# A change to a kernel

A Trainium2 kernel in raw Bass. Each change is traced through the code before it is run; then its result is given, and at the end why.

## The inputs

The reference program's inputs, by name, type and shape:

~~~text
L0_attn_a_x: float32 [2, 1024, 128]
L0_attn_a_W_qk: float32 [128, 2048]
L0_attn_a_W_out: float32 [1024, 128]
L0_attn_b_W_in: float32 [128, 512]
L0_attn_b_b_in: float32 [512]
L0_attn_b_conv_w: float32 [256, 3]
L0_attn_b_conv_b: float32 [256]
L0_attn_b_W_dt: float32 [256, 64]
L0_attn_b_b_dt: float32 [64]
L0_attn_b_W_B: float32 [256, 64]
L0_attn_b_b_B: float32 [64]
L0_attn_b_W_C: float32 [256, 64]
L0_attn_b_b_C: float32 [64]
L0_attn_b_W_si: float32 [64, 256]
L0_attn_b_b_si: float32 [256]
L0_attn_b_D: float32 [256]
L0_attn_b_W_out: float32 [256, 128]
L0_attn_b_b_out: float32 [128]
L0_ffn_gate_w: float32 [128, 16]
L0_ffn_gate_b: float32 [16]
L0_ffn_shared_wg: float32 [128, 64]
L0_ffn_shared_wu: float32 [128, 64]
L0_ffn_shared_wd: float32 [64, 128]
L0_ffn_experts_wg: float32 [16, 128, 64]
L0_ffn_experts_wu: float32 [16, 128, 64]
L0_ffn_experts_wd: float32 [16, 64, 128]
~~~

## The kernel

This version passes the check below. Parts that the changes do not touch are left out, as marked.

~~~python
from contextlib import ExitStack
import concourse.bass as bass
from concourse import mybir
FP32 = mybir.dt.float32
F32R = mybir.dt.float32r
BF16 = mybir.dt.bfloat16
I32 = mybir.dt.int32
ALU = mybir.AluOpType
ACT = mybir.ActivationFunctionType
AX = mybir.AxisListType
P = 128
BATCH, SEQ, D = 2, 1024, 128
TOKENS = BATCH * SEQ
TILES = TOKENS // P
BANK = 512
GROUPS = TOKENS // BANK
PER = BANK // P
EPS = 1e-5
HEADS, DH = 16, 64
PAIRS = HEADS // 2
# ... lines 21 to 26 left out
def wait(eng, sem, value):
    if not isinstance(value, int) or value > 0:
        eng.wait_ge(sem, value)
def bcast(ap, n):
    return ap.unsqueeze(2).to_broadcast([ap.shape[0], ap.shape[1], n])
class Scope:
# ... lines 33 to 45 left out
    def sem(self, name):
        return self.stack.enter_context(self.nc.semaphore(f"{self.tag}_{name}"))
def row_statistics(dve, stats, moments, x, small, count, done):
    for t in range(x.shape[1]):
        last = dve.bn_stats(stats[:, t, :], x[:, t, :])
# ... lines 51 to 53 left out
        last = dve.bn_aggr(moments[:, t, :], stats[:, t, :])
    last.then_inc(done, 1)
    return count + 1
def scale_rows(dve, out, x, moments, rstd, done):
    for t in range(x.shape[1]):
        last = dve.tensor_scalar(out[:, t, :], x[:, t, :], moments[:, t, 0:1], rstd[:, t:t + 1], ALU.subtract, ALU.mult)
    last.then_inc(done, 1)
def layernorm_transposed(nc, s, k, load, banks, xn, sync_first, vector_first, gpsimd_work):
    EARLY = GROUPS // BATCH
# ... lines 63 to 67 left out
    x_loaded = [s.sem(f"x_loaded{n}") for n in range(GROUPS)]
    small, varied, rooted, normed = s.sem("small"), s.sem("varied"), s.sem("rooted"), s.sem("normed")
    inverted = s.sem("inverted")
    transposed, high, low = s.sem("transposed"), s.sem("high"), s.sem("low")
# ... lines 72 to 87 left out
        dve.wait_ge(high, n + 1)
        c = slice(n * BANK, (n + 1) * BANK)
        dve.tensor_tensor(k.xlo[:, c], tp[n % EARLY][:, :], k.xhi[:, c].bitcast(FP32), ALU.subtract).then_inc(low, 1)
# ... lines 91 to 97 stand in the diff
            gpsimd_work(pool)
        @block.vector
        def _(dve):
            count = [0]
            def statistics(n):
                dve.wait_ge(x_loaded[n], 16)
                count[0] = row_statistics(dve, grp(stats, n), grp(moments, n), grp(k.x, n), small, count[0], varied)
            def invert(n):
                dve.wait_ge(rooted, n + 1)
                dve.reciprocal(cols(rstd, n), cols(sd, n)).then_inc(inverted, 1)
            for n in range(EARLY):
                statistics(n)
# ... lines 110 to 112 left out
            for n in range(EARLY, GROUPS):
                statistics(n)
# ... lines 115 to 117 left out
            for n in range(EARLY, GROUPS):
                invert(n)
        @block.scalar
        def _(act):
            act.wait_ge(k.ident_made, 2)
            for n in range(GROUPS):
                act.wait_ge(varied, n + 1)
                act.activation(cols(sd, n), grp(moments, n)[:, :, 1], ACT.Sqrt, bias=k.eps[:, :]).then_inc(rooted, 1)
# ... lines 126 to 138 left out
UNITS = PAIRS * BATCH
# ... lines 140 to 144 left out
NMAX = len(MAX_FILLS)
# ... lines 146 to 156 left out
def ring_uses():
    uses = [("K", 0, 0), ("Q", 0, 0), ("T", 0, 0)] + [("M", 0, m) for m in range(NMAX)] + [("K", 1, 0)]
    for unit in range(UNITS):
        more = unit + 1 < UNITS
        for r, row in enumerate(ROUNDS):
            if r == 0 and more:
                uses.append(("T", unit + 1, 0))
            uses += [(what, unit if what == "S" else unit + 1, n) for what, n in row if what == "S" or more]
            if r == 0 and more:
# ... lines 166 to 173 stand in the diff
        def two(name, dt=F32R):
            return [s.sb(f"{name}{u}", [P, SEQ], dt) for u in range(2)]
        qh, ql, kh, kl, m_rows = two("qh"), two("ql"), two("kh"), two("kl"), two("m_rows")
# ... lines 177 to 179 left out
        k_t = k.room[:, 0:SEQ]
# ... lines 181 to 194 left out
        consts, cleared = s.sem("consts"), s.sem("cleared")
        w_loaded, w_split = s.sem("w_loaded"), s.sem("w_split")
        proj_ready, hi_done, kt_done = s.sem("proj_ready"), s.sem("hi_done"), s.sem("kt_done")
        k_low, q_low = s.sem("k_low"), s.sem("q_low")
        knat_ps_ready, knat_done = s.sem("knat_ps_ready"), s.sem("knat_done")
        max_ready, max_taken, row_max_done = s.sem("max_ready"), s.sem("max_taken"), s.sem("row_max_done")
# ... lines 201 to 206 stand in the diff
            return slice(DH * l, DH * l + DH)
        def dens(g, halves):
            return 4 * (2 * g + halves) - (2 * halves if g == UNITS - 1 else 0)
        def quarter(l, c):
            return slice(DH * l + DH // 2 * c, DH * l + DH // 2 * (c + 1))
        def pair(what, unit, n=0):
            return ring[number[(what, unit, n)] % 3]
        def pair_free(pe, what, unit, n=0):
            at = number[(what, unit, n)] - 3
            if at < 0:
                return
            before, u, m = uses[at]
            if before == "S":
                pe.wait_ge(exp_done, NSLOT * u + m + 1)
            if before == "M":
                pe.wait_ge(max_taken, NMAX * u + m + 1)
            if before == "K":
                pe.wait_ge(hi_done, 2 * u + 1)
            if before == "Q":
                pe.wait_ge(q_low, u + 1)
            if before == "T":
                pe.wait_ge(knat_done, u + 1)
# ... lines 229 to 236 left out
        def load_w(sp, p):
            wait(sp, w_split, 2 * p)
            sp.dma_start(w_raw[:, :, :], wq_view[:, :, p * P:(p + 1) * P]).then_inc(w_loaded, 16)
        def split_w(pool, p):
            pool.wait_ge(w_loaded, 16 * (p + 1))
            wait(pool, proj_ready, 4 * (p - 1))
# ... lines 243 to 268 left out
        room = k.attn_t[:, 0:TOKENS].rearrange("p (t d) -> p t d", t=TILES)
        norm_rest, turn_rest, high_rest, low_rest, x_low = layernorm_transposed(
            nc, s, k, load_x, [out_ps, misc], room,
            lambda sp: load_w(sp, 0), clear, set_up)
        with nc.Block() as block:
            @block.sync
            def _(sp):
                def spread(g, half):
                    n, w = 2 * g + half, BANK // 2
                    sp.wait_ge(inv_done, n + 1)
                    wait(sp, out_used, n - 1)
                    for l in range(2):
                        for c in range(2):
                            for d in range(2):
                                sp.dma_start(inv[half][quarter(l, d), c * w:(c + 1) * w], inv_q[half][quarter(l, c), :])\
                                  .then_inc(inv_spread[half], 16)
                load_w(sp, 1)
                for unit in range(UNITS):
                    if unit % 2 == 0 and unit // 2 + 2 < PAIRS:
                        load_w(sp, unit // 2 + 2)
                    if unit:
                        spread(unit - 1, 1)
                    if unit < UNITS - 1:
                        spread(unit, 0)
# ... lines 293 to 298 stand in the diff
                    pool.wait_ge(exp_done, NSLOT * unit + SUM_NEEDS[n] + 1)
                    if unit and n == 0:
                        pool.wait_ge(den_ready, dens(unit - 1, 1))
                    if unit and n == HALF_SUMS[0]:
                        pool.wait_ge(den_ready, dens(unit - 1, 2))
                    wait(pool, summed, NSUM * unit + n)
                    def add(a, b, left, right):
                        return pool.tensor_tensor(sums[:, :, a * P:b * P], left, right, ALU.add)
                    def more(a, b, slot, seg):
                        return add(a, b, sums[:, :, a * P:b * P], part(slot, seg, a, b))
                    if n == 0:
                        done = add(1, 4, part(0, 0, 1, 4), part(1, 0, 1, 4))
                    elif n == 1:
                        done = pool.tensor_copy(sums[:, :, 0:P], part(0, 0, 0, 1))
                    elif n == 2:
                        done = more(3, 4, 1, 1)
                    elif n == 3:
                        done = more(2, 4, 2, 0)
                    elif n == 4:
                        done = add(4, 8, part(3, 0, 4, 8), part(4, 0, 4, 8))
                    elif n == 5:
                        done = more(6, 8, 2, 1)
                    elif n == 6:
                        done = more(4, 8, 5, 0)
                    elif n == 7:
                        done = more(4, 8, 6, 0)
                    elif n == 8:
                        done = more(4, 8, 7, 0)
                    elif n == 9:
                        done = more(5, 8, 8, 0)
                    else:
                        done = more(7, 8, 8, 1)
                    done.then_inc(summed, 1)
# ... lines 332 to 339 left out
            def _(act):
# ... lines 341 to 358 left out
                def invert(g, half):
                    n = 2 * g + half
                    act.wait_ge(den_ready, dens(g, half + 1))
                    wait(act, inv_spread[half], SPREADS * 16 * g)
                    if g < UNITS - 1:
                        to, den = inv_q[half][:, :], misc[:, 0:BANK // 2]
                    else:
                        to, den = inv[half][:, :], misc[:, :]
                        wait(act, out_used, n - 1)
# ... lines 368 to 401 left out
            def _(dve):
# ... lines 403 to 421 left out
                def join_maxima(unit):
                    dve.wait_ge(max_taken, NMAX * (unit + 1))
                    wait(dve, rows_ps_ready, 2 * unit)
                    dve.reduce_max(row_max[:, :, 0:QT], half_max[:, :, :, :], AX.X).then_inc(row_max_done, 1)
# ... lines 426 to 430 left out
                def scale_out(g, half):
                    if g < UNITS - 1:
                        dve.wait_ge(inv_spread[half], SPREADS * 16 * (g + 1))
                    else:
                        dve.wait_ge(inv_done, 2 * g + half + 1)
                    dve.wait_ge(av_done, 2 * (NBURST * g + (NBURST if half else 1)))
                    at = (g // BATCH) * TOKENS + (g % BATCH) * SEQ + half * BANK
                    dve.tensor_tensor(k.attn_t[:, at:at + BANK], out_ps[:, :], inv[half][:, :], ALU.mult)\
                       .then_inc(out_used, 1)
# ... lines 440 to 447 left out
                for unit in range(UNITS):
                    more = unit + 1 < UNITS
                    for r, row in enumerate(ROUNDS):
                        if r == 0:
                            if unit == 0:
                                max_rows(0)
                            if unit:
                                scale_out(unit - 1, 0)
# ... lines 456 to 460 left out
                        if r == NBURST - 1:
                            if more:
                                join_maxima(unit + 1)
                            if unit:
                                scale_out(unit - 1, 1)
                            if more:
# ... lines 467 to 474 stand in the diff
                    p, a = unit // 2, int(what == "K")
                    pe.wait_ge(w_split, 2 * p + 2)
                    pair_free(pe, what, unit)
                    for half in range(2):
                        at = (unit % BATCH) * SEQ + half * BANK
                        c, out = slice(at, at + BANK), pair(what, unit)[:, half, :]
# ... lines 481 to 484 left out
                def turn_keys(unit):
                    pe.wait_ge(kt_done, unit + 1)
                    pair_free(pe, "T", unit)
                    for j in range(QT):
                        for l in range(2):
                            last = pe.transpose(pair("T", unit)[:, l, j * DH:(j + 1) * DH], k_t[rows(l), j * P:(j + 1) * P],
                                                k.ident[rows(l), rows(l)])
                    last.then_inc(knat_ps_ready, 1)
                def max_scores(unit, m):
                    u, out = unit % 2, pair("M", unit, m)
                    pe.wait_ge(hi_done, 2 * unit + 2)
                    pair_free(pe, "M", unit, m)
# ... lines 497 to 502 left out
                def turn_max(unit):
                    pe.wait_ge(row_max_done, unit + 1)
                    wait(pe, ln_done, 2 * unit - 1)
# ... lines 506 to 531 left out
                def outputs(g, r):
                    if r == 0:
                        pe.wait_ge(knat_done, g + 1)
                        wait(pe, out_used, 2 * g)
                    if r == 1:
                        pe.wait_ge(out_used, 2 * g + 1)
# ... lines 538 to 548 left out
                def denominators(g, half):
                    pe.wait_ge(summed, NSUM * g + HALF_SUMS[half])
                    if half:
                        pe.wait_ge(rows_done, min(g + 2, UNITS))
                    wait(pe, ln_done, 2 * g + half)
                    for l in range(2):
                        if g == UNITS - 1:
                            pe.matmul(misc[rows(l), :], ones[:, :], sums[:, l, half * BANK:(half + 1) * BANK],
                                      start=True, stop=True).then_inc(den_ready, 1)
                            continue
                        for c in range(2):
# ... lines 560 to 565 stand in the diff
                pe.wait_ge(consts, 11)
                pe.wait_ge(cleared, 4)
                for m in range(NMAX):
                    if m == NMAX // 2:
                        turn_rest(pe)
                    max_scores(0, m)
                pe.wait_ge(x_low, GROUPS)
                project(1, "K")
                for unit in range(UNITS + 1):
                    more = unit + 1 < UNITS
                    for r, row in enumerate(ROUNDS):
                        if r == 0 and unit < UNITS:
# ... lines 578 to 583 stand in the diff
                            continue
                        if r == 3:
                            denominators(unit, 0)
                        if r == 0 and more:
# ... lines 588 to 590 left out
                                scores(unit, n)
                            elif more:
                                max_scores(unit + 1, n)
                        if r == 0 and more:
# ... lines 595 to 600 stand in the diff
LAST = STEPS - 1
NSTEPS = STEPS * GROUPS
PREPARE = dict(statistics=-21, root=-17, norm=-14, residual=-13, turn=-12, high=-12,
               low=-12, logits=-10, sigmoid=-9, natural=-8, route1=-8, route2=-7, route3=-7, turn_w=-5, w_high=-5)
FINISH = dict(add_up=0, statistics=2, root=4, norm=5, turn=7, high=7, low=7)
# ... lines 606 to 610 left out
ORDER = ["source", "add_up", "sigmoid"] + [p for p in PREPARE if p != "sigmoid"]
def agenda(pieces, with_finish, tiles=False):
    found = []
    for n in range(GROUPS):
        for piece in pieces:
            if piece == "source":
                found += [(at, piece, n, t) for t, at in enumerate(SOURCE_TILES[n])] if tiles else \
                    [(SOURCE_ADDED[n], piece, n, 0)]
            if piece in PREPARE:
                at = PREPARE[piece] + STEPS * n
                if piece == "root" and n == 1:
                    at = PREPARE["sigmoid"]
                at = OWN.get(n, {}).get(piece, at)
                found.append((at, piece, n, "prepare"))
            if piece in FINISH and (with_finish and n + 1 < GROUPS or piece == "add_up"):
                at = FINISH_FIRST.get(piece, FINISH[piece]) if n == 0 else FINISH[piece]
                found.append((at + STEPS * (n + 1), piece, n, "finish"))
    return sorted(found, key=lambda f: (f[0], ORDER.index(f[1])))
class GroupNorm:
    def __init__(self, s, tag):
        self.xn = s.sb(f"{tag}_xn", [P, PER, D])
        self.stats, self.moments = s.sb(f"{tag}_stats", [P, PER, 6]), s.sb(f"{tag}_moments", [P, PER, 2])
        self.sd, self.rstd = [s.sb(f"{tag}_{n}", [P, PER]) for n in ("sd", "rstd")]
        self.bank = None
        self.small, self.varied, self.rooted, self.normed, self.turned, self.high, self.low = [
            s.sem(f"{tag}_{n}") for n in ("small", "varied", "rooted", "normed", "turned", "high", "low")]
    def statistics(self, dve, n, x):
        row_statistics(dve, self.stats, self.moments, x, self.small, 2 * n, self.varied)
    def norm(self, dve, n, x):
        dve.wait_ge(self.rooted, n + 1)
        rstd = self.rstd if self.bank is None else self.bank
        dve.reciprocal(rstd[:, :], self.sd[:, :]).then_inc(self.small, 1)
        dve.wait_ge(self.small, 2 * n + 2)
        wait(dve, self.turned, n)
        if self.bank is None:
            return scale_rows(dve, self.xn, x, self.moments, self.rstd, self.normed)
        for t in range(PER):
            last = dve.scalar_tensor_tensor(out=self.xn[:, t, :], in0=x[:, t, :], scalar=self.moments[:, t, 0:1],
                                            in1=self.bank[:, t:t + 1].to_broadcast([P, D]), op0=ALU.subtract, op1=ALU.mult)
        last.then_inc(self.normed, 1)
    def low_part(self, dve, n, lo, hi, bank):
        dve.wait_ge(self.high, n + 1)
        dve.tensor_tensor(lo, bank[:, :], hi.bitcast(FP32), ALU.subtract).then_inc(self.low, 1)
    def root(self, act, n, eps):
        act.wait_ge(self.varied, n + 1)
        act.activation(self.sd[:, :], self.moments[:, :, 1], ACT.Sqrt, bias=eps[:, :]).then_inc(self.rooted, 1)
    def high_part(self, act, n, hi, bank):
        act.wait_ge(self.turned, n + 1)
        act.activation(hi, bank[:, :], ACT.Copy).then_inc(self.high, 1)
    def turn(self, pe, n, bank, ident):
        pe.wait_ge(self.normed, n + 1)
# ... lines 662 to 668 stand in the diff
        gate = [s.sb(f"gate{r}", [P, BANK]) for r in range(BUFS)]
        prod = [s.sb(f"prod{r}", [P, BANK]) for r in range(BUFS)]
        hid = [s.sb(f"hid{r}", [P, BANK]) for r in range(BUFS)]
        wb = [s.sb(f"wb{r}", [P, BANK]) for r in range(SPREAD)]
        wb_loaded = [s.sem(f"wb_loaded{r}") for r in range(SPREAD)]
# ... lines 674 to 683 stand in the diff
            after.bank = own[:, PER:2 * PER]
        at = 2 * PER
        rec, at = own[:, at:at + PER], at + PER
# ... lines 687 to 694 left out
        logit_ready, scored, nat_ready, nat_read = [s.sem(n) for n in ("logit_ready", "scored", "nat_ready", "nat_read")]
        route_step, w_ready, wt_ready, wt_done, wt_stored = [
            s.sem(n) for n in ("route_step", "w_ready", "wt_ready", "wt_done", "wt_stored")]
        wt_far = nc.dram_tensor(f"{tag}_wt_far", [2, EXPERTS, BANK], FP32)
        if weights:
# ... lines 700 to 702 left out
            loaded, split, padded, low_split, iota_made = [
                s.sem(n) for n in ("loaded", "split", "padded", "low_split", "iota_made")]
        def grp(t, n):
            return t[:, n * PER:(n + 1) * PER, :]
# ... lines 707 to 714 stand in the diff
                while todo and todo[0][0] <= g:
                    emit(*todo.pop(0)[1:])
                if g == -1:
                    step(None)
            step(NSTEPS)
            for item in todo:
                emit(*item[1:])
        with nc.Block() as block:
            @block.tensor
            def _(pe):
# ... lines 725 to 730 left out
                def down(g):
                    n, st = divmod(g, STEPS)
                    pe.wait_ge(hid_ready, g + 1)
                    if st == 0:
                        wait(pe, acc_used, n)
# ... lines 736 to 740 left out
                def step(g):
                    if g is None:
                        pe.wait_ge(added, 3 - early)
                        if weights:
# ... lines 745 to 751 left out
                    if st == 0:
                        pe.wait_ge(before.low, n + 1)
                    if g == 1:
                        pe.wait_ge(added, GROUPS - early)
                    wait(pe, gated, g - RING + 1)
                    up(g_ps[r], f.wg_hi, f.wg_lo, st, n).then_inc(g_ready, 1)
                    wait(pe, hid_ready, g - RING + 1)
                    up(u_ps[r], f.wu_hi, f.wu_lo, st, n).then_inc(u_ready, 1)
                    if g == 0:
                        emit("logits", 1, "first")
                    if g > 1:
# ... lines 763 to 770 stand in the diff
                    elif piece == "turn" and kind == "prepare":
                        wait(pe, nat_read, n)
                        before.turn(pe, n, misc[0], k.ident)
                    elif piece == "turn":
                        if n == 0:
                            pe.wait_ge(before.low, GROUPS)
                        else:
                            pe.wait_ge(nat_read, GROUPS)
                            pe.wait_ge(after.low, n)
                        after.turn(pe, n, misc[0], k.ident)
                    elif piece == "logits" and (n != 1 or kind == "first"):
                        if n == 0 and weights:
                            pe.wait_ge(low_split, 1)
                        pe.wait_ge(before.low, n + 1)
                        wait(pe, wt_done, n)
# ... lines 786 to 790 left out
                    elif piece == "natural":
                        pe.wait_ge(scored, n + 1)
                        if next_norm:
                            wait(pe, after.low, n - 2)
# ... lines 795 to 798 left out
                    elif piece == "turn_w":
# ... lines 800 to 803 left out
                interleave(("source", "turn", "logits", "natural", "turn_w"), emit, step, tiles=True)
            @block.scalar
            def _(act):
                def step(g):
# ... lines 808 to 810 left out
                    wait(act, hid_ready, g - BUFS + 1)
                    act.activation(gate[g % BUFS][:, :], g_ps[g % RING][:, :], ACT.Silu).then_inc(gated, 1)
                def emit(piece, n, kind):
# ... lines 814 to 828 left out
                    elif piece == "sigmoid":
                        act.wait_ge(logit_ready, n + 1)
                        wait(act, nat_ready, n)
                        act.activation(score_t[:, :], misc[1][0:EXPERTS, :], ACT.Sigmoid, bias=f.gate_b[:, :])\
                           .then_inc(scored, 1)
                    elif piece == "w_high":
                        act.wait_ge(wt_ready, n + 1)
                        wait(act, wt_stored, 16 * n)
                        act.activation(f.wt[:, :], misc[1][0:EXPERTS, :], ACT.Copy).then_inc(wt_done, 1)
                        if ahead_of and n == 0:
                            ahead_of.split_high(act)
                interleave(("root", "high", "sigmoid", "w_high"), emit, step)
            @block.vector
            def _(dve):
                count = [0]
                def then(ins):
                    count[0] += 1
                    ins.then_inc(route_step, 1)
                    dve.wait_ge(route_step, count[0])
                def step(g):
# ... lines 849 to 857 left out
                    wait(dve, down_done, g - BUFS + 1)
                    left = prod[r] if st < LAST else gate[r]
                    dve.tensor_tensor(hid[r][:, :], left[:, :], u_ps[g % RING][:, :], ALU.mult).then_inc(hid_ready, 1)
                def emit(piece, n, kind):
# ... lines 862 to 875 stand in the diff
                    elif piece == "norm":
                        if norm is before:
                            wait(dve, summed, n)
                        norm.norm(dve, n, grp(k.x, n))
                    elif piece == "low":
                        norm.low_part(dve, n, k.xlo[:, cols(n)], k.xhi[:, cols(n)], misc[0])
                        if weights and n == 0 and norm is before:
# ... lines 883 to 885 left out
                    elif piece == "route1":
                        if weights and n == 0:
# ... lines 888 to 896 left out
                        dve.reduce_sum(den[:, :], top[:, :, 0:2], AX.X)
# ... lines 898 to 900 left out
                    elif piece == "route2":
# ... lines 902 to 907 left out
                    elif piece == "route3":
                        then(dve.tensor_tensor(parts[:, :, :, :], picked[:, :, :, :],
                                               share[:, :, :].unsqueeze(3).to_broadcast([P, 2, PER, EXPERTS]), ALU.mult))
                        wait(dve, wt_ready, n)
                        dve.reduce_sum(w[:, :, :], parts.rearrange("p r t e -> p t e r"), AX.X).then_inc(w_ready, 1)
# ... lines 913 to 917 left out
                    elif piece == "add_up":
                        dve.wait_ge(down_done, STEPS * (n + 1))
                        dve.wait_ge(summed, n + 1)
                        dve.tensor_tensor(grp(k.x, n), grp(k.xr, n),
                                          acc[:, :].rearrange("p (t d) -> p t d", t=PER), ALU.add).then_inc(acc_used, 1)
# ... lines 923 to 925 left out
            def _(pool):
# ... lines 927 to 934 left out
                def step(g):
# ... lines 936 to 938 left out
                    if st < LAST:
# ... lines 940 to 942 left out
                        wait(pool, hid_ready, g - BUFS + 1)
                        pool.tensor_tensor(prod[g % BUFS][:, :], gate[g % BUFS][:, :], wb[q % SPREAD][:, :], ALU.mult)\
                            .then_inc(weighted, 1)
                def emit(piece, n, kind):
                    wait(pool, summed, n)
                    pool.wait_ge(before.normed, n + 1)
                    pool.tensor_tensor(grp(k.xr, n), grp(k.x, n), before.xn[:, :, :], ALU.add).then_inc(summed, 1)
                    if ahead_of and n == 0:
                        ahead_of.scale_taps(pool)
                    if ahead_of and n == 1:
                        ahead_of.split_low(pool)
                interleave(("residual",), emit, step)
            if True:
                @block.sync
                def _(sp):
                    def spread(n, st):
                        q = LAST * n + st
                        wait(sp, weighted, q - SPREAD + 1)
                        for e in range(2):
# ... lines 962 to 969 stand in the diff
                        for n in ("wg", "wu"):
                            sp.dma_start(raw[n][:, 0:EXPERTS, :], weights[f"experts_{n}"].rearrange("e d i -> d e i"))\
                              .then_inc(loaded, 16)
                            sp.dma_start(raw[n][:, EXPERTS, :], weights[f"shared_{n}"]).then_inc(loaded, 16)
                        sp.dma_start(f.wd[:, 0:EXPERTS // 2, :],
                                     weights["experts_wd"].rearrange("(p e) i d -> (e i) p d", e=2)).then_inc(loaded, 16)
                        sp.dma_start(f.wd[0:INTER, EXPERTS // 2, :], weights["shared_wd"]).then_inc(loaded, 16)
                        if ahead_of:
                            ahead_of.load(sp)
                        sp.wait_ge(loaded, 16 * 8)
                    for n in range(GROUPS + 1):
                        if n < GROUPS:
# ... lines 982 to 986 left out
                        if n and store is not None:
                            sp.wait_ge(acc_used, n)
                            sp.dma_start(grp(store, n - 1), grp(k.x, n - 1)).then_inc(stored, 16)
                        for st in range(SPREAD, LAST if n < GROUPS else 0):
                            spread(n, st)
                    if store is not None:
                        sp.wait_ge(stored, 16 * GROUPS)
class StateSpaceWeights:
    def __init__(self, s, ins):
        KT = INNER // P
        self.ins, self.loaded, self.w_in_loaded = ins, s.sem("ssm_loaded"), s.sem("ssm_w_in_loaded")
        self.scaled, self.split = s.sem("ssm_scaled"), s.sem("ssm_split")
# ... lines 999 to 1008 left out
        self.w_out, self.b_out = s.sb("w_out", [P, KT, D]), s.sb("b_out", [P, D])
        self.count = 0
    def load(self, sp):
        def dma(dst, src):
            slow = src.ap[-1][0] != 1
            sp.dma_start(dst, src, allow_slow_non_contiguous=slow).then_inc(self.loaded, 16)
            self.count += 16
        def col(v):
            return v.rearrange("(c p) -> p c", p=P)
        ins = self.ins
        sp.dma_start(self.w_main[:, :], ins["W_in"][:, 0:INNER]).then_inc(self.w_in_loaded, 16)
        sp.dma_start(self.w_raw[:, TAPS, :], ins["W_in"][:, INNER:2 * INNER]).then_inc(self.w_in_loaded, 16)
        sp.dma_start(self.tap_row[:, :, :].rearrange("p c t -> p (c t)"),
                     ins["conv_w"].rearrange("c t -> (c t)").partition_broadcast(P)).then_inc(self.w_in_loaded, 16)
        dma(self.b_row[:, :], ins["b_in"][0:INNER].partition_broadcast(2))
        dma(self.b_in[:, :], col(ins["b_in"]))
        dma(self.conv_w[:, :, :], ins["conv_w"].rearrange("(c p) t -> p c t", p=P))
        dma(self.conv_b[:, :], col(ins["conv_b"]))
        dma(self.skip[:, :], col(ins["D"]))
        for n in ("dt", "B", "C"):
            dma(self.w_s[n][:, :, :], ins[f"W_{n}"].rearrange("(c p) n -> p c n", p=P))
            for b in range(BATCH):
                dma(self.b_s[n][b * STATE:(b + 1) * STATE, :], ins[f"b_{n}"].rearrange("(p a) -> p a", a=1))
        for b in range(BATCH):
            dma(self.w_si[b * STATE:(b + 1) * STATE, :], ins["W_si"])
        dma(self.b_si[:, :], col(ins["b_si"]))
        dma(self.w_out[:, :, :], ins["W_out"].rearrange("(c p) n -> p c n", p=P))
        dma(self.b_out[:, :], ins["b_out"].partition_broadcast(P))
        sp.wait_ge(self.loaded, self.count)
# ... lines 1038 to 1049 left out
SSM_USES = [("main", i) for i in range(SETS)] + [("gate", 0), ("gate", 1)] + \
# ... lines 1051 to 1054 left out
def state_space(nc, k, v, z, source, first):
    KT = INNER // P
    LATE = GROUPS - 1
    with Scope(nc, "ss") as s:
# ... lines 1059 to 1061 left out
        def room(n):
# ... lines 1063 to 1074 left out
        main_ready, main_sig, xs_done = s.sem("main_ready"), s.sem("main_sig"), s.sem("xs_done")
        gate_ready, gate_done = s.sem("gate_ready"), s.sem("gate_done")
        link, edged, summed_up = s.sem("link"), s.sem("edged"), s.sem("summed_up")
        ssm_ready, dt_done, skipped = s.sem("ssm_ready"), s.sem("dt_done"), s.sem("skipped")
        y_done, nat_ready = s.sem("y_done"), s.sem("nat_ready")
        varied, rooted, normed, yt_ready, yt_done = [
            s.sem(n) for n in ("varied", "rooted", "normed", "yt_ready", "yt_done")]
        out_ready, closed = s.sem("out_ready"), s.sem("closed")
        first_z, sourced, biased, added = s.sem("first_z"), s.sem("sourced"), s.sem("biased"), s.sem("added")
# ... lines 1084 to 1088 left out
        def bank_free(pe, what, i):
# ... lines 1090 to 1093 left out
            if at >= 0:
                before, j = SSM_USES[at]
                pe.wait_ge({"main": xs_done, "gate": gate_done, "out": closed}[before], j + 1)
# ... lines 1097 to 1104 left out
        def half(h):
# ... lines 1106 to 1109 left out
        with nc.Block() as block:
            @block.gpsimd
            def _(pool):
# ... lines 1113 to 1115 left out
                pool.tensor_tensor(k.x[:, :, :], k.x[:, :, :], each, ALU.add).then_inc(biased, 1)
                for i in range(2 * SETS):
                    h, b, c = tile(i)
                    pool.wait_ge(xs_done, i + 1)
                    pool.tensor_scalar(z[c][:, tokens(b, h)], xs[c][:, tokens(b, h)], v.skip[:, c:c + 1],
                                       b_si[:, c:c + 1], ALU.mult, ALU.add).then_inc(skipped, 1)
# ... lines 1122 to 1127 left out
            def _(pe):
# ... lines 1129 to 1198 left out
                def first_source():
# ... lines 1200 to 1203 left out
                    last.then_inc(sourced, 1)
# ... lines 1205 to 1229 left out
            def _(act):
                def use_main(i):
# ... lines 1232 to 1235 left out
                    wait(act, xs_done, i - 1)
# ... lines 1237 to 1247 left out
                def root(h):
                    act.preload_act_table_set("sqrt_and_others")
                    act.wait_ge(varied, h + 1)
                    act.activation(sd[:, h, :], moments[:, h, :, 1], ACT.Sqrt, bias=k.eps[:, :]).then_inc(rooted, 1)
                    act.preload_act_table_set("sigmoid_and_others")
                def copy(h):
                    act.wait_ge(yt_ready, h + 1)
                    act.activation(yt[:, half(h)], turn_ps[:, :], ACT.Copy).then_inc(yt_done, 1)
# ... lines 1256 to 1284 left out
            def _(dve):
                count = [0]
                def then(ins):
                    count[0] += 1
                    ins.then_inc(link, 1)
                    dve.wait_ge(link, count[0])
                def edges():
                    taps = v.tap_row[0:2, :, :]
                    dve.scalar_tensor_tensor(out=v.edge[:, :], in0=taps[:, :, 1], scalar=k.ident[0:2, 0:1],
                                             in1=taps[:, :, 0], op0=ALU.mult, op1=ALU.add).then_inc(edged, 1)
# ... lines 1295 to 1297 left out
                def biases():
                    w = v.conv_w
                    dve.tensor_tensor(v.bias[:, :], w[:, :, 0], w[:, :, 1], ALU.add).then_inc(summed_up, 1)
                    dve.wait_ge(summed_up, 1)
                    dve.tensor_tensor(v.bias[:, :], v.bias[:, :], w[:, :, 2], ALU.add).then_inc(summed_up, 1)
# ... lines 1303 to 1305 left out
                    dve.tensor_tensor(v.bias[:, :], v.bias[:, :], v.conv_b[:, :], ALU.add).then_inc(summed_up, 1)
                    dve.wait_ge(summed_up, 4)
                def silu(i):
                    h, b, c = tile(i)
                    dve.wait_ge(main_sig, i + 1)
                    dve.scalar_tensor_tensor(out=xs[c][:, tokens(b, h)], in0=bank("main", i)[:, :], scalar=v.bias[:, c:c + 1],
                                             in1=sig[i % 2], op0=ALU.add, op1=ALU.mult).then_inc(xs_done, 1)
                def scan(h):
# ... lines 1314 to 1319 left out
                    first = 0.0 if h == 0 else state[:, BANK - 1:BANK]
                    then(dve.tensor_tensor_scan(state[:, r], decay[:, r], drive[:, r], first, ALU.mult, ALU.add))
                    dve.wait_ge(ssm_ready, 3 * h + 3)
                    dve.scalar_tensor_tensor(out=y[:, r], in0=st_ps[2][:, :], scalar=b_s["C"][:, :],
                                             in1=state[:, r], op0=ALU.add, op1=ALU.mult).then_inc(y_done, 1)
                natural = turn_ps[:, :].rearrange("p (t s) -> p t s", s=STATE)
                def statistics(h):
                    dve.wait_ge(nat_ready, h + 1)
                    count[0] = row_statistics(dve, stats[:, h, :, :], moments[:, h, :, :], natural, link, count[0], varied)
                def norm(h):
                    dve.wait_ge(varied, h + 1)
                    then(dve.tensor_tensor(y_c[:, h, :, :], natural, bcast(moments[:, h, :, 0], STATE), ALU.subtract))
                    dve.wait_ge(rooted, h + 1)
# ... lines 1333 to 1372 left out
                dve.wait_ge(sourced, 1)
                dve.wait_ge(biased, 1)
                dve.tensor_tensor(first_x, first_x, st_ps[0][:, :].rearrange("p (t d) -> p t d", t=PER), ALU.add)\
                   .then_inc(added, 1)
                dve.wait_ge(added, 1)
                first.statistics(dve, 0, first_x)
# ... lines 1379 to 1386 left out
def hybrid_block_kernel(nc, ins, out):
    x_view = ins["attn_a_x"].rearrange("b (t p) d -> p (b t) d", p=P)
    out_view = out.rearrange("b (t p) d -> p (b t) d", p=P)
    def pick(prefix):
        return {n[len(prefix):]: a for n, a in ins.items() if n.startswith(prefix)}
    with Scope(nc, "all") as s:
        k = Box()
        k.x = s.sb("x", [P, TILES, D])
        k.xhi = s.sb("xhi", [P, TOKENS], F32R)
        k.xlo = s.sb("xlo", [P, TOKENS], F32R)
        k.ident = s.sb("ident", [P, P])
        k.eps = s.sb("eps", [P, 1])
        k.ident_made = ident_made = s.sem("ident_made")
        with nc.Block() as block:
            @block.gpsimd
            def _(pool):
                pool.memset(k.eps[:, :], EPS).then_inc(ident_made, 1)
                pool.memset(k.ident[:, :], 0.0).then_inc(ident_made, 1)
# ... lines 1405 to 1414 stand in the diff
            w_out_loaded = a1.sem("w_out_loaded")
# ... lines 1416 to 1425 stand in the diff
    shape = [P, EXPERTS + 2, INTER]
    f.wg_hi, f.wg_lo = r.sb("wg_hi", shape, F32R), r.sb("wg_lo", shape, F32R)
    f.wu_hi, f.wu_lo = r.sb("wu_hi", shape, F32R), r.sb("wu_lo", shape, F32R)
    f.wd = r.sb("wd", [P, STEPS, D])
    f.gate_hi, f.gate_lo = r.sb("gate_hi", [P, EXPERTS], F32R), r.sb("gate_lo", [P, EXPERTS], F32R)
    f.gate_b = r.sb("gate_b", [EXPERTS, 1])
    f.wt = r.sb("wt", [EXPERTS, BANK])
# ... lines 1433 to 1446 stand in the diff
            for c in range(KT):
                last = pe.matmul(out, z[c][:, tile * P:(tile + 1) * P], ssm.w_out[:, c, :],
                                 start=(c == 0), stop=(c == KT - 1))
# ... lines 1450 to 1456 stand in the diff
    from concourse.bass_utils import run_bass_kernel_spmd
    nc = bacc.Bacc("TRN2", target_bir_lowering=False, num_devices=1)
    arrays, ins = {}, {}
    for name, a in inputs.items():
        a = np.ascontiguousarray(a)
        arrays[f"in_{name}"] = a
        ins[name[len("L0_"):]] = nc.dram_tensor(f"in_{name}", a.shape, mybir.dt.from_np(a.dtype),
                                                kind="ExternalInput").ap()
    out = nc.dram_tensor("out", (BATCH, SEQ, D), FP32, kind="ExternalOutput").ap()
    hybrid_block_kernel(nc, ins, out)
    result = run_bass_kernel_spmd(nc, [arrays], core_ids=[0])
    return result.results[0]["out"]
~~~

## The check

Each version is built for the chip and then run in the instruction-level simulator with its race detector on. The run must end, and the outputs must be finite and agree with the reference within bounds. A version can fail by a data race, a semaphore race, a deadlock, NaN or inf, wrong values, a read of memory that it has not written, or a refusal by the build. The simulator fills memory that was never written with NaN and refuses most reads of bytes that still belong to an earlier tile. The race detector takes semaphore waits and drains, with what follows from them, as order. Queue order serves between TensorE's matmuls and transposes, except in the row-tile case below; on another engine it does not order a compute instruction's write after an earlier compute instruction's read, whatever the distance. It also counts as data races, when nothing orders them, two engines on one PSUM bank and 32-partition quadrant, reads included; two matmuls from different row tiles of one tiling mode into one bank and quadrant; and two Pool instructions in which different Q7 cores both read or both write the same 16 partitions, the cores being counted from each operand's start partition. A wait on an engine's compute instruction covers its earlier compute instructions. Most reads of SBUF or PSUM bytes last written under another tensor's name are refused, padding included.

## Change 1, to the kernel above

~~~diff
--- before.py
+++ after.py
@@ -91,7 +91,8 @@
     with nc.Block() as block:
         @block.sync
         def _(sp):
-            load(sp, x_loaded)
+            for n in range(GROUPS):
+                load(sp, n, x_loaded[n])
             sync_first(sp)
         @block.gpsimd
         def _(pool):
@@ -166,8 +167,8 @@
                 uses.append(("Q", unit + 1, 0))
             if r == NBURST - 1 and unit + 2 < UNITS:
                 uses.append(("K", unit + 2, 0))
-    return uses
-def attention(nc, k, w_qk, load_x, load_w_out):
+    return uses + [("X", UNITS, 0)]
+def attention(nc, k, w_qk, load_x, load_w_out, early, early_ready, first):
     uses = ring_uses()
     number = {use: i for i, use in enumerate(uses)}
     with Scope(nc, "at") as s:
@@ -201,6 +202,8 @@
         rows_ps_ready, rows_done = s.sem("rows_ps_ready"), s.sem("rows_done")
         scores_ready, exp_done, av_done, summed = s.sem("scores_ready"), s.sem("exp_done"), s.sem("av_done"), s.sem("summed_up")
         den_ready, ln_done, inv_done, out_used = s.sem("den_ready"), s.sem("ln_done"), s.sem("inv_done"), s.sem("out_used")
+        x_again = [s.sem(f"x_again{n}") for n in range(GROUPS)]
+        sourced, added = s.sem("sourced"), s.sem("added")
         inv_spread = [s.sem(f"inv_spread{h}") for h in range(2)]
         wq_view = w_qk.rearrange("d (a c) -> d a c", a=2)
         def rows(l):
@@ -293,6 +296,12 @@
                 sp.wait_ge(knat_ps_ready, UNITS)
                 sp.wait_ge(k_low, UNITS)
                 load_w_out(sp)
+                for half in range(2):
+                    sp.wait_ge(den_ready, dens(UNITS - 1, half + 1))
+                    for n in (half, half + 2):
+                        load_x(sp, n, x_again[n])
+                for n in range(GROUPS):
+                    sp.wait_ge(x_again[n], 16)
             @block.gpsimd
             def _(pool):
                 def add_up(unit, n):
@@ -467,8 +476,18 @@
                                 max_rows(unit + 1)
                             if unit + 2 < UNITS:
                                 keys_low(dve, unit + 2)
-                for half in range(2):
-                    scale_out(UNITS - 1, half)
+                def add_early(n):
+                    dve.wait_ge(sourced, n + 1)
+                    dve.wait_ge(x_again[n], 16)
+                    x = k.x[:, n * PER:(n + 1) * PER, :]
+                    dve.tensor_tensor(x, x, pair("X", UNITS)[:, n, :].rearrange("p (t d) -> p t d", t=PER), ALU.add)\
+                       .then_inc(added, 1)
+                scale_out(UNITS - 1, 0)
+                add_early(0)
+                dve.wait_ge(added, 1)
+                first.statistics(dve, 0, k.x[:, 0:PER, :])
+                scale_out(UNITS - 1, 1)
+                add_early(1)
             @block.tensor
             def _(pe):
                 def project(unit, what):
@@ -560,6 +579,15 @@
                             at = half * BANK + c * BANK // 2
                             pe.matmul(misc[quarter(l, c), 0:BANK // 2], ones[:, 0:DH // 2], sums[:, l, at:at + BANK // 2],
                                       start=True, stop=True).then_inc(den_ready, 1)
+                def early_tiles(a, b):
+                    if a == 0:
+                        early_ready(pe)
+                        pe.wait_ge(out_used, 2 * (UNITS - 1))
+                        pair_free(pe, "X", UNITS)
+                    for t in range(a, b):
+                        last = early(pe, t, pair("X", UNITS)[:, t // PER, t % PER * P:(t % PER + 1) * P])
+                        if t % PER == PER - 1:
+                            last.then_inc(sourced, 1)
                 project(0, "K")
                 project(0, "Q")
                 turn_keys(0)
@@ -578,6 +606,8 @@
                             turn_max(unit)
                         if unit:
                             outputs(unit - 1, r)
+                        if unit == UNITS and r < 2:
+                            early_tiles(2 * r, 2 * r + 2)
                         if r == 1 and unit:
                             denominators(unit - 1, 1)
                         if unit == UNITS:
@@ -595,6 +625,7 @@
                             project(unit + 1, "Q")
                         if r == NBURST - 1 and unit + 2 < UNITS:
                             project(unit + 2, "K")
+                early_tiles(PER, 2 * PER)
 RING = 2
 BUFS = 3
 SPREAD = 4
@@ -662,7 +693,7 @@
         for t in range(PER):
             last = pe.transpose(bank[:, t * P:(t + 1) * P], self.xn[:, t, :], ident[:, :])
         last.then_inc(self.turned, 1)
-def mixture(nc, tag, k, f, source, source_ready=None, load_x=None, weights=None, next_norm=False, store=None, ahead_of=None, first=None):
+def mixture(nc, tag, k, f, source, first, early=1, rooted=True, weights=None, next_norm=False, store=None, ahead_of=None):
     with Scope(nc, tag) as s:
         g_ps, u_ps, acc, misc = s.ps("g", RING), s.ps("u", RING), s.ps("acc"), s.ps("misc", 2)
         src_ps = [g_ps[0], g_ps[1], u_ps[0], u_ps[1]]
@@ -674,10 +705,8 @@
         g_ready, u_ready = s.sem("g_ready"), s.sem("u_ready")
         gated, weighted = s.sem("gated"), s.sem("weighted")
         hid_ready, down_done, acc_used, stored = s.sem("hid_ready"), s.sem("down_done"), s.sem("acc_used"), s.sem("stored")
-        x_loaded = [s.sem(f"x_loaded{n}") for n in range(GROUPS if load_x else 0)]
         sourced, added, summed = s.sem("sourced"), s.sem("added"), s.sem("summed")
-        before, after = first or GroupNorm(s, "before"), GroupNorm(s, "after") if next_norm else None
-        early = 1 if first else 0
+        before, after = first, GroupNorm(s, "after") if next_norm else None
         own = s.ps("own")
         before.bank = own[:, 0:PER]
         if next_norm:
@@ -707,8 +736,9 @@
         def cols(n):
             return slice(n * BANK, (n + 1) * BANK)
         def interleave(pieces, emit, step, tiles=False):
-            todo = [item for item in agenda(pieces, next_norm, tiles)
-                    if item[2] >= early or item[1] not in ("source", "statistics", "root")]
+            def done(piece, n):
+                return piece == "source" and n < early or n == 0 and (piece == "statistics" or piece == "root" and rooted)
+            todo = [item for item in agenda(pieces, next_norm, tiles) if not done(item[1], item[2])]
             for g in range(-1, NSTEPS):
                 if g >= 0:
                     step(g)
@@ -763,8 +793,6 @@
                         down(g - 2)
                 def emit(piece, n, kind):
                     if piece == "source":
-                        if source_ready and n == 0 and kind == 0:
-                            source_ready(pe)
                         last = source(pe, n * PER + kind, src_ps[n][:, kind * P:(kind + 1) * P])
                         if kind == PER - 1:
                             last.then_inc(sourced, 1)
@@ -862,14 +890,12 @@
                     norm = before if kind == "prepare" else after
                     if piece == "source":
                         dve.wait_ge(sourced, n + 1 - early)
-                        if load_x:
-                            dve.wait_ge(x_loaded[n], 16)
                         dve.tensor_tensor(grp(k.x, n), grp(k.x, n),
                                           src_ps[n][:, :].rearrange("p (t d) -> p t d", t=PER), ALU.add)\
                            .then_inc(added, 1)
                     elif piece == "statistics":
                         if norm is before:
-                            dve.wait_ge(added, n + 1 - early)
+                            wait(dve, added, n + 1 - early)
                         else:
                             dve.wait_ge(acc_used, n + 1)
                         norm.statistics(dve, n, grp(k.x, n))
@@ -962,8 +988,6 @@
                             sp.dma_start(wb[q % SPREAD][e * INTER:(e + 1) * INTER, :],
                                          wt_far[n % 2, 2 * st + e, :].partition_broadcast(INTER))\
                               .then_inc(wb_loaded[q % SPREAD], 16)
-                    if load_x:
-                        load_x(sp, x_loaded)
                     if weights:
                         sp.dma_start(gate_raw[:, :], weights["gate_w"]).then_inc(loaded, 16)
                         sp.dma_start(f.gate_b[:, :], weights["gate_b"].rearrange("(e a) -> e a", a=1)).then_inc(loaded, 16)
@@ -1405,10 +1429,8 @@
                 pool.wait_ge(ident_made, 2)
                 pool.affine_select(out=k.ident[:, :], in_=k.ident[:, :], compare_op=ALU.not_equal, fill=1.0,
                                    base=0, pattern=[[-1, P]], channel_multiplier=1)
-        def load_x(sp, sems):
-            for n in range(GROUPS):
-                sp.dma_start(k.x[:, n * PER:(n + 1) * PER, :], x_view[:, n * PER:(n + 1) * PER, :])\
-                  .then_inc(sems[n], 16)
+        def load_x(sp, n, sem):
+            sp.dma_start(k.x[:, n * PER:(n + 1) * PER, :], x_view[:, n * PER:(n + 1) * PER, :]).then_inc(sem, 16)
         with Scope(nc, "a1") as a1:
             k.attn_t = a1.sb("attn_t", [P, PAIRS * BATCH * SEQ])
             k.room = a1.sb("room", [P, PAIRS * D])
@@ -1416,10 +1438,18 @@
             def load_w_out(sp):
                 sp.dma_start(k.room[:, :].rearrange("r (p n) -> r p n", p=PAIRS),
                              ins["attn_a_W_out"].rearrange("(p r) n -> r p n", r=P)).then_inc(w_out_loaded, 16)
-            attention(nc, k, ins["attn_a_W_qk"], load_x, load_w_out)
+            w_out = k.room[:, :].rearrange("r (p n) -> r p n", p=PAIRS)
+            def attention_out(pe, tile, out):
+                for p in range(PAIRS):
+                    last = pe.matmul(out, k.attn_t[:, p * TOKENS + tile * P:p * TOKENS + (tile + 1) * P], w_out[:, p, :],
+                                     start=(p == 0), stop=(p == PAIRS - 1))
+                return last
+            k.first = GroupNorm(a1, "first")
+            attention(nc, k, ins["attn_a_W_qk"], load_x, load_w_out, attention_out,
+                      lambda pe: pe.wait_ge(w_out_loaded, 16), k.first)
             with Scope(nc, "rest") as r:
-                rest(nc, k, r, ins, pick, load_x, w_out_loaded, out_view)
-def rest(nc, k, r, ins, pick, load_x, w_out_loaded, out_view):
+                rest(nc, k, r, ins, pick, attention_out, out_view)
+def rest(nc, k, r, ins, pick, attention_out, out_view):
     KT = INNER // P
     k.xr = r.sb("xr", [P, TILES, D])
     f = Box()
@@ -1433,14 +1463,8 @@
     f.iota = r.sb("iota", [P, PER, EXPERTS])
     ssm = StateSpaceWeights(r, pick("attn_b_"))
     with Scope(nc, "m1w"):
-        w_out = k.room[:, :].rearrange("r (p n) -> r p n", p=PAIRS)
-        def attention_out(pe, tile, out):
-            for p in range(PAIRS):
-                last = pe.matmul(out, k.attn_t[:, p * TOKENS + tile * P:p * TOKENS + (tile + 1) * P], w_out[:, p, :],
-                                 start=(p == 0), stop=(p == PAIRS - 1))
-            return last
-        mixture(nc, "m1", k, f, attention_out, source_ready=lambda pe: pe.wait_ge(w_out_loaded, 16), load_x=load_x,
-                weights=pick("ffn_"), next_norm=True, ahead_of=ssm)
+        mixture(nc, "m1", k, f, attention_out, k.first, early=2, rooted=False, weights=pick("ffn_"), next_norm=True,
+                ahead_of=ssm)
     with Scope(nc, "m2w") as w:
         z = [w.sb(f"z{c}", [P, TOKENS]) for c in range(KT)]
         def ssm_out(pe, tile, out):
@@ -1450,7 +1474,7 @@
             return last
         first = GroupNorm(w, "first")
         state_space(nc, k, ssm, z, ssm_out, first)
-        mixture(nc, "m2", k, f, ssm_out, store=out_view, first=first)
+        mixture(nc, "m2", k, f, ssm_out, first, store=out_view)
 def kernel(**inputs):
     import numpy as np
     import concourse.bacc as bacc
~~~

### Trace

1. The diff, hunk by hunk.
 - `load(sp, n, x_loaded[n])`: the first x loads, one call per group, same semaphores.
 - `ring_uses` gains a last use `("X", UNITS, 0)`. `attention` gains `early, early_ready, first`.
 - New semaphores `x_again0..3`, `sourced`, `added`.
 - SP reloads `k.x` groups at the tail of attention, gated by `den_ready`.
 - DVE tail: `add_early(0)`, `first.statistics`, `add_early(1)` around the last `scale_out` calls.
 - PE: `early_tiles` writes tiles 0 to 7 of the output projection into the X pair.
 - `mixture` signature: `first, early=1, rooted=True`. The x load semaphores go. `before = first`.
 - `interleave`: a new filter `done(piece, n)`.
 - PE drops `source_ready`. DVE drops the x wait, and the statistics wait becomes `wait(...)`. SP drops `load_x`.
 - Kernel level: `load_x` takes n, `attention_out` moves up, `k.first = GroupNorm(a1, "first")`, m1 runs with `early=2, rooted=False`, m2 passes `first`.

2. First loads. Four DMAs go to groups 0..3, each adding 16 to `x_loaded[n]`. `statistics(n)` waits `x_loaded[n]` at 16. The new loop makes the same four increments.

3. Ring slot of X. Which use held it before? `pair_free` looks at `uses[number - 3]`. In unit 15 `more` is false, so only "S" uses are appended and the one three back is an S. The branch `pe.wait_ge(exp_done, NSLOT * u + m + 1)` waits for ACT's reading of those two banks. The two newer S uses hold the other two pairs. X writes only its own pair, so no bank is shared with a live reader.

4. Are the attention outputs complete for tiles 0..7? These tiles are tokens 0..1023, batch 0, thus even units 0..14. PE waits `out_used` at 2 * 15 = 30, which DVE reaches with `scale_out(14, 1)` in unit 15. Unit 15 writes p = 7, tokens 1024..2047, which these tiles never read. `w_out` is covered by `early_ready`, a wait for 16 on `w_out_loaded`, and SP issues that load before its new `den_ready` waits. Each tile closes its group at p = 7 before the next `start` in the same bank, so cleared written-bits harm no open sum.

5. Reload of `k.x`. The halves `(half, half + 2)` fit `sums[:, l, half*BANK:...]` laid over x, group 2l + half; the aliasing lines are left out. `den_ready` counts 8 for each of units 0..14, 120 in all, then 2 per half. `dens(15,1)` = 4*31 - 2 = 122 and `dens(15,2)` = 128 - 4 = 124. Both counts are reachable. PE waited on `summed` before those matmuls, so the Pool writes are ordered too. Pool sums from n = 4 on touch only blocks 4..8, the second half, consistent with the early reload of the first.

6. Tail order, looking for a cycle. PE in unit 16, r = 0: outputs, tiles 0 and 1. DVE `scale_out(15,0)` needs `inv_done` 31 and the r = 0 outputs, and gives `out_used` 31. PE at r = 1 waits 31, then runs tiles 2 and 3, giving `sourced` 1, then `denominators(15,1)`, den 124. DVE `add_early(0)` needs `sourced` 1 and `x_again[0]`, issued after den 122. `scale_out(15,1)` needs `inv_done` 32, after den 124. The final tiles 4..7 give `sourced` 2, and `x_again[1]` follows 124. No cycle appears. DVE reads X bank 0 while PE fills bank 1, which are different banks.

7. `first.statistics` waits `added` 1 before it reads x. It leaves `small` 1 and `varied` 1. In m1, ACT's root for n = 0 waits `varied` 1, met already; `rooted=False` keeps that root. Semaphore names differ by scope, "a1" against "m2w". Attention grows by about 2.2 KiB per partition; the total cannot be formed from the printed lines.

8. m1 counts with early = 2. DVE adds groups 2 and 3 with `sourced` 1 and 2, giving `added` 1 and 2. Prepare statistics: n = 1 waits 0 (skipped; the data was finished in attention), n = 2 waits 1, n = 3 waits 2. PE waits `3 - early` = 1 before the first step and `GROUPS - early` = 2 at g = 1. These agree with `src_ps[2]` = `u_ps[0]` and `src_ps[3]` = `u_ps[1]`.

9. The filter. What does `done` drop in m1? It returns true for `n == 0 and (piece == "statistics" or ...)`. It receives `item[1], item[2]`, piece and n, but not the kind in `item[3]`. The agenda for m1 has `next_norm=True`, so `with_finish` is true, and FINISH holds `statistics=2`. Items `(at, "statistics", n, "finish")` therefore exist for n = 0, 1, 2. The n = 0 finish item matches `done` just as the prepare item does. Both are removed.

10. Was this harmless in the old filter? In m1 `early` was 0, so `item[2] >= early` kept everything. In m2 `next_norm` is false and no finish statistics exist. Only the new m1 combines the filter with the finish pieces.

11. Following it. The only increment of `after.varied` is in `row_statistics` through `after.statistics`. It now runs for n = 1 and 2 only, so it ends at 2. ACT still emits the finish roots: `root` is kept since `rooted` is False. `after.root` for n = 0, 1, 2 waits `varied` at 1, 2, 3. The wait for 3 is never met, whatever times FINISH_FIRST gives.

12. It sticks sooner if the finish norm of n = 0 precedes the statistics of n = 1 on DVE, as the default offsets give (5 + STEPS against 2 + 2*STEPS, for STEPS above 3; SPREAD = 4 and `range(SPREAD, LAST)` suggest so). DVE sits in `dve.wait_ge(self.rooted, n + 1)` for `after`; ACT sits in `act.wait_ge(self.varied, n + 1)`, whose increment lies behind DVE's wait. Each waits on the other. PE, Pool and SP then stall as well.

13. m2 with early = 1, rooted True: source, statistics and root of n = 0 are dropped, as before, and no finish pieces exist there. That call is unharmed but never reached.

14. Weighing. Attention's new tail holds up in its waits and banks on the printed lines; unseen aliasing and space leave a small residue. The missing finish statistics of group 0 in m1 is certain on every schedule: `after.varied` reaches 2 where 3 is awaited. The forecast is a hang in the first mixture, with ACT waiting on `after.varied` and DVE on `after.rooted`.

Verdict before the run: it deadlocks (chance of passing: 3 in 100).

### Result

The version deadlocked.

~~~text
DeadlockException: Deadlock detected!
simulate(): machine quiescent with 41 timeline(s) still parked — deadlock:
  core 0 I-7474: parked on SemWait { wait: SyncWait { sync_type: semaphore, id: 163, ant_name: Some("m1_gated"), wait_mode: sem_ge_imm, wait_value: Some(15), wait_reg: None }, receive_overhead_ns: 29 }
  core 0 I-7861: parked on SemWait { wait: SyncWait { sync_type: semaphore, id: 173, ant_name: Some("m1_after_varied"), wait_mode: sem_ge_imm, wait_value: Some(1), wait_reg: None }, receive_overhead_ns: 8 }
~~~

## Trying a fix

Step 9 found it: `done` also drops the finish statistics of group 0. `m1_after_varied` awaited at 1 is ACT's first `after.root`; `m1_gated` at 15 matches PE's `g - RING + 1` at g = 16, behind stalled ACT. The filter must see the kind.

~~~diff
--- before.py
+++ after.py
@@ -737,7 +737,9 @@
             return slice(n * BANK, (n + 1) * BANK)
         def interleave(pieces, emit, step, tiles=False):
-            def done(piece, n):
-                return piece == "source" and n < early or n == 0 and (piece == "statistics" or piece == "root" and rooted)
-            todo = [item for item in agenda(pieces, next_norm, tiles) if not done(item[1], item[2])]
+            def done(piece, n, kind):
+                if piece == "source":
+                    return n < early
+                return n == 0 and kind == "prepare" and (piece == "statistics" or piece == "root" and rooted)
+            todo = [item for item in agenda(pieces, next_norm, tiles) if not done(*item[1:])]
             for g in range(-1, NSTEPS):
                 if g >= 0:
~~~

The finish statistics of group 0 return, so `after.varied` reaches 3 and `after.small` again matches `2 * n + 2`. The prepare statistics stay dropped, and source items are still judged by group alone. No count or space is added. The run already got through attention into the first mixture. What remains is a race or wrong value that the deadlock hid, perhaps in the reload of `k.x` or left-out lines; a pass is likely. Chance of passing: 88 in 100.

The patched version passed the check.

The pass confirms that the dropped item was the fault and that nothing it hid trips the check; the patched version was not run on a chip. It does not confirm that PE held the wait for 15, since the message names no engine. The patch cures the fault: the missing statistics run again. It gives up no overlap and no part of the change, and the printed code shows no other place to mend.

## Why change 1 failed

The rule is in the code: a wait needs an increment that can still be reached, and a filter over `agenda` has to tell work done elsewhere from work that only shares its piece name and group. A chip would hang as well. Before the change m1 had `early = 0`, which kept every item, and m2, the call that did filter, has no finish statistics.

The trace in hindsight. The forecast of the trace was right; step 9 decided it by noticing that the kind in `item[3]` is not passed.

Step 14 is false in "`after.varied` reaches 2 where 3 is awaited": the run stopped at the first finish root, with the count at 0. Step 11's "it ends at 2" falls with it; step 12 had already moved toward the earlier stop.

Step 12's "DVE sits in" the rooted wait, which step 14 repeats, is not confirmed. With the default offsets DVE likely stops in the step before that norm, for want of a gate that the stalled ACT has not made. The step also rested on the unprinted STEPS and FINISH_FIRST.

Step 13's "no finish pieces exist there" is too wide: `agenda` still gives m2 its `add_up` finish items. The filter does not match them, so its conclusion stands.

Step 5's overlay of sums on x rested on left-out lines. The patched version keeps attention's new tail and passed, which settles that doubt and the space for the simulator.

To carry over. When a filter drops work that was moved elsewhere, list every item it matches, by all fields of the tuple, for each caller. Then check that each wait on the dropped item's semaphore still has its increment.
